# Softmax weights and the layer-norm work tile moved from SBUF into the PSUM bank of the id row, with a second exp and a new semaphore

A Trainium2 kernel in raw Bass, reviewed for correctness before it was run.

## The reference

~~~python
import numpy as np
import jax
import jax.numpy as jnp
def _softmax(x, axis=-1):
    return jax.nn.softmax(x, axis=axis)
def _gelu(x):
    return jax.nn.gelu(x, approximate=True)
def _silu(x):
    return jax.nn.silu(x)
def _sigmoid(x):
    return jax.nn.sigmoid(x)
def _layernorm(x, axis=-1, eps=1e-05):
    m = jnp.mean(x, axis=axis, keepdims=True)
    v = jnp.var(x, axis=axis, keepdims=True)
    return (x - m) / jnp.sqrt(v + eps)
def _scatter_add(tgt, idx, src, axis=0):
    return tgt.at[idx].add(src)
def _segment_sum(src, seg, n):
    return jax.ops.segment_sum(src, seg, n)
kernel_name = 'mk_gnn_resnorm_d1_gnn_r8_0db782'
def setup_inputs(seed: int=0):
    np.random.seed(seed)
    _w = jnp.asarray
    def _rec_inputs():
        import jax
        import jax.numpy as jnp
        _gk = jax.random.key(seed)
        x = -0.0001006 + 1 * jax.random.normal(jax.random.fold_in(_gk, 1), (6250, 96), jnp.float32)
        src = jax.random.randint(jax.random.fold_in(_gk, 2), (100000,), 0, 6250, jnp.int32)
        dst = jax.random.randint(jax.random.fold_in(_gk, 3), (100000,), 0, 6250, jnp.int32)
        _o = jnp.argsort(dst, stable=True)
        src = src[_o]
        dst = dst[_o]
        edge_attr_96 = 5.93493e-05 + 1.00006 * jax.random.normal(jax.random.fold_in(_gk, 11), (100000, 96), jnp.float32)
        return (x, src, dst, edge_attr_96)
    x, src, dst, edge_attr_96 = _rec_inputs()
    def _L0_gnn_setup():
        import jax, jax.numpy as jnp
        import numpy as np
        N_NODES = 6250
        N_EDGES = 100000
        IN_DIM = 96
        NUM_HEADS = 8
        HEAD_DIM = IN_DIM // NUM_HEADS
        key = jax.random.key(seed)
        ks = jax.random.split(key, 11)
        s = 1.0 / np.sqrt(IN_DIM)
        return {'x': jax.random.normal(ks[0], (N_NODES, IN_DIM), dtype=jnp.float32), 'edge_index': jax.random.randint(ks[1], (2, N_EDGES), 0, N_NODES, dtype=jnp.int64), 'edge_attr': jax.random.normal(ks[2], (N_EDGES, IN_DIM), dtype=jnp.float32), 'Wq': jax.random.normal(ks[3], (IN_DIM, IN_DIM), dtype=jnp.float32) * s, 'bq': jax.random.normal(ks[4], (IN_DIM,), dtype=jnp.float32) * s, 'Wk': jax.random.normal(ks[5], (IN_DIM, IN_DIM), dtype=jnp.float32) * s, 'bk': jax.random.normal(ks[6], (IN_DIM,), dtype=jnp.float32) * s, 'We': jax.random.normal(ks[7], (IN_DIM, IN_DIM), dtype=jnp.float32) * s, 'be': jax.random.normal(ks[8], (IN_DIM,), dtype=jnp.float32) * s, 'Wv': jax.random.normal(ks[9], (IN_DIM, IN_DIM), dtype=jnp.float32) * s, 'bv': jax.random.normal(ks[10], (IN_DIM,), dtype=jnp.float32) * s}
    _L0_gnn_all = _L0_gnn_setup()
    _L0_gnn_in = {k: v for k, v in _L0_gnn_all.items() if k in ('Wq', 'bq', 'Wk', 'bk', 'We', 'be', 'Wv', 'bv')}
    del _L0_gnn_all
    return {'x': x, 'src': src, 'dst': dst, 'edge_attr_96': edge_attr_96, 'L0_gnn_Wq': _L0_gnn_in['Wq'], 'L0_gnn_bq': _L0_gnn_in['bq'], 'L0_gnn_Wk': _L0_gnn_in['Wk'], 'L0_gnn_bk': _L0_gnn_in['bk'], 'L0_gnn_We': _L0_gnn_in['We'], 'L0_gnn_be': _L0_gnn_in['be'], 'L0_gnn_Wv': _L0_gnn_in['Wv'], 'L0_gnn_bv': _L0_gnn_in['bv']}
def reference(x, src, dst, edge_attr_96, L0_gnn_Wq, L0_gnn_bq, L0_gnn_Wk, L0_gnn_bk, L0_gnn_We, L0_gnn_be, L0_gnn_Wv, L0_gnn_bv):
    import jax
    import jax.numpy as jnp
    def _L0_gnn_ref(x, edge_index, edge_attr, Wq, bq, Wk, bk, We, be, Wv, bv):
        import jax, jax.numpy as jnp
        import numpy as np
        N_NODES = 6250
        N_EDGES = 100000
        IN_DIM = 96
        NUM_HEADS = 8
        HEAD_DIM = IN_DIM // NUM_HEADS
        N = x.shape[0]
        H, D = (NUM_HEADS, HEAD_DIM)
        Q_h = (x @ Wq + bq).reshape(N, H, D)
        K_h = (x @ Wk + bk).reshape(N, H, D)
        V_h = (x @ Wv + bv).reshape(N, H, D)
        E = (edge_attr @ We + be).reshape(-1, H, D)
        src_idx = edge_index[0]
        dst_idx = edge_index[1]
        src = K_h[src_idx]
        dest = Q_h[dst_idx]
        score = src * dest / jnp.sqrt(jnp.asarray(D, x.dtype))
        score = score * E
        score = jnp.exp(jnp.clip(score.sum(-1, keepdims=True), -5.0, 5.0))
        msg = V_h[src_idx] * score
        wV = jax.ops.segment_sum(msg, dst_idx, num_segments=N)
        Z = jax.ops.segment_sum(score, dst_idx, num_segments=N)
        h_out = wV / (Z + 1e-06)
        return h_out.reshape(N, H * D)
    edge_index = jnp.stack([src, dst])
    x = _layernorm(x + _L0_gnn_ref(x, edge_index, edge_attr_96, L0_gnn_Wq, L0_gnn_bq, L0_gnn_Wk, L0_gnn_bk, L0_gnn_We, L0_gnn_be, L0_gnn_Wv, L0_gnn_bv), axis=-1)
    return x
_drawn_inputs = setup_inputs
def setup_inputs(seed=0):
    import zlib
    import numpy as np
    out = dict(_drawn_inputs(seed))
    spreads = {}
    factors = {}
    for name, (base, spread) in spreads.items():
        noise = np.random.default_rng([zlib.crc32(name.encode()), seed]).standard_normal(out[name].shape)
        drawn = base * np.exp(spread * noise) if base else spread * noise
        out[name] = jnp.asarray(drawn.astype(out[name].dtype))
    for name, factor in factors.items():
        out[name] = (out[name] * factor).astype(out[name].dtype)
    return out
~~~

## The kernel before

This version passed the check below.

Parts that the change does not touch are left out, as marked.

~~~python
import concourse.bass as bass
from concourse import mybir
from contextlib import ExitStack
P = 128
N = 6250
E = 100000
D = 96
H = 8
HD = D // H
DA = D + 1
T = 8
GE = T * P
NB = 96
TAIL_TILES = (8, 4, 2)
NG = NB + len(TAIL_TILES)
NW = -(-N // P)
NR = (NW + 1) * P
ML = D + H
EPS_Z = 1e-6
EPS_LN = 1e-5
U = 8
CLOSE = 2 * U
TURNS = NB // U
XG = 4
KV_CHUNKS = (4, 6, 10, 10, 8, 6, 4, 2)
Q_CHUNKS = (10, 10, 10, 10, 5, 5)
OT = NW
QB = 5
QW = 42
QR = 3 * QW
PW = 104
LEFT = 20
BG = 4
NBLK = NB // BG + 1
BC = 3
BW = BC * P
BT = 2 * BG
QRING = 4
EAR = 4
RELR = 2 * BG
NX = NR + 4 * P
BLOCK_STEPS = 11
BLOCK_PLACES = {(0, 1): 0, (0, 2): 1, (0, 3): 2, (0, 4): 3, (0, 5): 4, (1, 0): 5, (1, 1): 6, (2, 0): 7, (2, 1): 8, (2, 2): 9,
# ... lines 44 to 48 left out
def gnn_program(nc, xT, xrows, src, dst_group, dst_tile, eaT, w_node, w_edge, out):
    f32, bf16, i32 = mybir.dt.float32, mybir.dt.bfloat16, mybir.dt.int32
    ALU, ACT, AX = mybir.AluOpType, mybir.ActivationFunctionType, mybir.AxisListType
    kv_table = nc.dram_tensor("kv_table", (NR, 2 * D), f32, kind="Internal").ap()
    q_table = nc.dram_tensor("q_table", (NR, 3 * D), bf16, kind="Internal").ap()
    rel_table = nc.dram_tensor("rel_table", (NG, GE), bf16, kind="Internal").ap()
    range_table = nc.dram_tensor("range_table", (2, NG, 2), f32, kind="Internal").ap()
    acc_table = nc.dram_tensor("acc_table", (NR, ML), f32, kind="Internal").ap()
    ctx = ExitStack()
    with ctx:
        def sb(name, shape, dt):
            return ctx.enter_context(nc.sbuf_tensor(name, shape, dt))
        def ps(name, shape, dt):
            return ctx.enter_context(nc.psum_tensor(name, shape, dt))
        sems = []
        def sem(name):
            sems.append(ctx.enter_context(nc.semaphore(name)))
# ... lines 66 to 99 left out
        node_id = sb("node_id", [P, 1], f32)
        node_row = sb("node_row", [P, P], f32)
        idx = sb("idx", [P, NG * T], i32)
        ea = sb("ea", [DA, EAR, GE], f32)
        qwin = sb("qwin", [P, QRING, 2, D], bf16)
        place = sb("place", [P, 2, T, PW], f32)
        q_rest = place[:].rearrange("p s t c -> p (s t c)")[:, 0:2 * QB * D].rearrange("p (b j d) -> p b j d", b=2, j=QB)
        qke = sb("qke", [P, T, D], f32)
        logit = sb("logit", [P, T * H], f32)
        clipped = sb("clipped", [P, 2, T * H], f32)
        msg = sb("msg", [P, 2, T, ML], f32)
        accT = sb("accT", [ML, 2, BW], f32)
        accs = sb("accs", [QW, ML], f32)
        xb = sb("xb", [P, 2, BC, D], f32)
        xlast = sb("xlast", [P, 1, D], f32)
        yb = sb("yb", [P, BC, D], f32)
        ob = sb("ob", [P, 2, BC, D], f32)
        rzb = sb("rzb", [P, 2, BC, H], f32)
        bn = sb("bn", [P, BC, 6], f32)
        stat = sb("stat", [P, BC, 2], f32)
        spread = sb("spread", [P, 6, BC], f32)
        psE = ps("psE", [P, 2, 512], f32)
        psQ = ps("psQ", [P, 2, 512], f32)
        psA = ps("psA", [P, 512], f32)
        psT = ps("psT", [P, 2, 512], f32)
        psI = ps("psI", [P, 512], f32)
        ps_ids = psI[:, 0:P]
        kv_banks = [psE[:, 0], psE[:, 1], psA[:], psT[:, 0]]
        turn_banks, conv_banks = [psE[:, 1], psT[:, 0], psQ[:, 0], psQ[:, 1]], [psA[:], psT[:, 1]]
        q_banks = [psQ[:, 0], psQ[:, 1], psT[:, 1], psE[:, 0]]
        w_in, we_in, dst_in, ones_set = sem("w_in"), sem("we_in"), sem("dst_in"), sem("ones_set")
        xt_in = [sem(f"xt_in{c}") for c in range(len(KV_CHUNKS))]
        ids_made, ids_up, zero_set = sem("ids_made"), sem("ids_up"), sem("zero_set")
        kv_mm, kv_up, kv_out = sem("kv_mm"), sem("kv_up"), sem("kv_out")
        q_mm, q_hi, q_r, q_mid, q_up = sem("q_mm"), sem("q_hi"), sem("q_r"), sem("q_mid"), sem("q_up")
        q_out = sem("q_out")
        range_up, range_out, range_in = sem("range_up"), sem("range_out"), sem("range_in")
        tables_chain, tables_up, rel_out = sem("tables_chain"), sem("tables_up"), sem("rel_out")
        idx_in, idx_rest_in = sem("idx_in"), sem("idx_rest_in")
        xg_in = [sem(f"xg_in{i}") for i in range(XG)]
        turned, turned_up, conv_mm, conv_up = sem("turned"), sem("turned_up"), sem("conv_mm"), sem("conv_up")
        kv_in = [sem(f"kv_in{i}") for i in range(U)]
        ea_in = [sem(f"ea_in{i}") for i in range(EAR)]
        rel_in = [sem(f"rel_in{i}") for i in range(RELR)]
        qwin_in = [sem(f"qwin_in{i}") for i in range(QRING)]
        block_up, block_turned = sem("block_up"), sem("block_turned")
        xb_in = [sem(f"xb_in{i}") for i in range(2)]
        xlast_in, ob_out = sem("xlast_in"), sem("ob_out")
        block_steps, block_root = sem("block_steps"), sem("block_root")
        stats_seen = sem("stats_seen")
        window_up, acc_out = sem("window_up"), sem("acc_out")
        e_done, q_done, sum_done = sem("e_done"), sem("q_done"), sem("sum_done")
        pick_done, place_done = sem("pick_done"), sem("place_done")
        e_up, qe_done, t_done = sem("e_up"), sem("qe_done"), sem("t_done")
        qke_done, logit_done = sem("qke_done"), sem("logit_done")
        clip_done, msg_done = sem("clip_done"), sem("msg_done")
        wt_done = sem("wt_done")
        last_root = sem("last_root")
        log_done, fin_done = sem("log_done"), sem("fin_done")
        loads_begun, stores_begun = sem("loads_begun"), sem("stores_begun")
        def column(at):
            return max(0, sum(tiles(n) for n in range(at - at % BG, at)) * T - LEFT)
        def tiles(at):
            return TAIL_TILES[at - NB] if at >= NB else T
        def engine_turns(eng, body, unrolled):
            if unrolled:
                for at in range(NG + 1):
                    body(at // U, at % U, at)
                return
            for at in range(2 * U):
                body(at // U, at % U, at)
            with eng.Fori(2, TURNS - 1) as r:
# ... lines 172 to 175 left out
        def edge_pass(first):
            def load_rel(sp, g, slot):
                sp.dma_start(rel[0:QR, slot],
                             rel_table[bass.ds(g, 1), :].broadcast_to([QR, GE])).then_inc(rel_in[slot], 16)
            def load_ea(sp, g, slot):
                sp.dma_start(ea[0:D, slot].unsqueeze(1),
                             eaT[bass.ds(g, 1)].rearrange("g d e -> d g e")).then_inc(ea_in[slot], 16)
            def window_rows(sp, g, count):
# ... lines 184 to 190 left out
            with nc.Block() as block:
                @block.sync
                def _(sp):
                    if first:
# ... lines 195 to 204 left out
                        for c, (tile, size) in enumerate(chunked(KV_CHUNKS)):
# ... lines 206 to 212 left out
                            if c == 2:
                                sp.wait_ge(range_out, 16)
                                sp.dma_start(ranges_all[:].rearrange("p m c -> p (m c)"),
                                             range_table.rearrange("m g h -> (m g h)").unsqueeze(0)
                                             .broadcast_to([P, 4 * NG])).then_inc(range_in, 16)
                    sp.wait_ge(tables_up, 1)
                    sp.dma_start(rel_table, rel_group[:]).then_inc(rel_out, 16)
# ... lines 220 to 246 left out
                    def store_rows(q, half, at):
                        base = sp.value_load(block_int[0:1, bass.ds(q, 1)], min_val=0, max_val=NR - P)
                        if at >= 3 * BG:
                            sp.wait_ge(ob_out, 16 * q)
                            sp.sem_inc(stores_begun, 1)
                        sp.wait_ge(fin_done, BC * q + BC)
                        sp.dma_start(out[bass.ds(base, BW), :].rearrange("(p t) d -> p (t d)", p=P),
                                     ob[:, half].rearrange("p t d -> p (t d)")).then_inc(ob_out, 16)
# ... lines 255 to 279 left out
                    if first:
# ... lines 281 to 283 left out
                        sp.wait_ge(ob_out, 16 * (NBLK - 1))
                        sp.wait_ge(fin_done, BC * (NBLK - 1) + 1)
                        sp.dma_start(out[bass.ds(base, P), :], ob[:, 0, 0]).then_inc(ob_out, 16)
                        sp.wait_ge(ob_out, 16 * NBLK)
# ... lines 288 to 293 left out
                def _(pool):
# ... lines 295 to 299 left out
                    def gathers(at):
                        if at >= U:
                            pool.wait_ge(msg_done, at - U + 1)
                        if first and at >= CLOSE:
                            pool.wait_ge(q_done, at - 1)
# ... lines 305 to 328 left out
                def _(pe):
                    if first:
                        pe.wait_ge(w_in, 16)
                        pe.wait_ge(ones_set, 1)
                        for c, (tile, size) in enumerate(chunked(KV_CHUNKS)):
                            pe.wait_ge(xt_in[c], 16)
                            nodes = xt[0:DA, tile * P:(tile + size) * P].rearrange("d (p t) -> d t p", t=size)
                            for t in range(0, size, 2):
                                n = (tile + t) // 2
                                if n >= 4:
                                    pe.wait_ge(kv_up, n - 3)
                                for j in range(2):
                                    last = nc.tensor.matmul(kv_banks[n % 4][:, j * 2 * D:(j + 1) * 2 * D],
                                                            nodes[:, t + j], wn[:, 0:2 * D],
                                                            start=True, stop=True)
                                last.then_inc(kv_mm, 1)
                        pe.wait_ge(kv_up, NR // P // 2)
                        for tile, size in chunked(Q_CHUNKS):
                            nodes = xt[0:DA, tile * P:(tile + size) * P].rearrange("d (p t) -> d t p", t=size)
                            for t in range(0, size, QB):
                                n = (tile + t) // QB
                                if n >= 4:
                                    pe.wait_ge(q_r, n - 3)
                                for j in range(QB):
                                    last = nc.tensor.matmul(q_banks[n % 4][:, j * D:(j + 1) * D],
                                                            nodes[:, t + j], wn[:, 2 * D:3 * D],
                                                            start=True, stop=True)
                                last.then_inc(q_mm, 1)
                        pe.wait_ge(we_in, 16)
                        pe.wait_ge(ones_set, 2)
                        pe.wait_ge(q_r, NR // P // QB)
                    def halves_of(at):
                        return [(h, min(GE // 2, tiles(at) * P - h * GE // 2)) for h in range(-(-tiles(at) * 2 // T))]
                    def edge_rows(r, k, at):
                        g = U * r + k
                        pe.wait_ge(ea_in[k % EAR], 16 * lap(r, k, EAR))
                        if at >= 1:
                            pe.wait_ge(qe_done, g)
                        for h, size in halves_of(at):
                            edge = h * GE // 2
# ... lines 369 to 371 left out
                    def query_rows(r, k, at):
                        g = U * r + k
                        pe.wait_ge(qwin_in[k % QRING], 32 * lap(r, k, QRING))
                        pe.wait_ge(pick_done, g + 1)
                        for h, size in halves_of(at):
                            last = nc.tensor.matmul(
# ... lines 378 to 380 left out
                    def to_rows(r, k, at):
                        g = U * r + k
                        pe.wait_ge(qe_done, g + 1)
                        for t in range(tiles(at)):
                            last = nc.tensor.transpose(psT[:, t % 2, t // 2 * D:(t // 2 + 1) * D],
                                                       qe[0:D, k % 2, t * P:(t + 1) * P], identity[0:D, 0:D])
                        last.then_inc(t_done, 1)
                    def turn_block(q, half, chunks):
                        pe.wait_ge(block_up, q + 1)
                        nodes = accT[:, half, 0:chunks * P].rearrange("f (p t) -> f t p", t=chunks)
                        for t in range(chunks):
                            last = nc.tensor.transpose(psA[:, t * ML:(t + 1) * ML], nodes[:, t], identity[0:ML, 0:ML])
                        last.then_inc(block_turned, 1)
                    def carry_column(q):
# ... lines 395 to 397 left out
                    def products(r, k, at):
                        g = U * r + k
                        if first and BG <= at < NG and at % BG == 0:
                            turn_block(U // BG * r + k // BG - 1, 1 - k // BG, BC)
                        if at + 1 < NG:
                            to_rows(r, k + 1, at + 1)
                        if at + 2 < NG:
                            edge_rows(r, k + 2, at + 2)
                            query_rows(r, k + 2, at + 2)
                        if at < NG:
                            s = k % 2
                            if first and at % BG == 0:
                                if at >= BG:
                                    pe.wait_ge(block_steps, BLOCK_STEPS * (U // BG) * r + BLOCK_STEPS * (k // BG - 1) + 3)
                                nc.tensor.matmul(psA[0:ML, 0:BW], blank[:, 0:ML], blank[:], start=True, stop=False)
                                if at >= BG:
                                    nc.tensor.matmul(psA[0:ML, 0:1], identity[0:ML, 0:ML],
                                                     accT[:, 1 - k // BG, bass.ds(carry_column(U // BG * r + k // BG), 1)],
                                                     start=False, stop=False)
                            pe.wait_ge(msg_done, g + 1)
                            for t in range(tiles(at)):
                                if first:
                                    off = column(at)
                                    opens, closes = False, t == tiles(at) - 1 and (at % BG == BG - 1 or at == NG - 1)
                                else:
                                    off = 0
                                    opens, closes = at == 0 and t == 0, at == NG - 1 and t == tiles(at) - 1
                                last = nc.tensor.matmul(psA[0:ML, off:off + PW], msg[:, s, t], place[:, s, t],
                                                        start=opens, stop=closes)
                            last.then_inc(sum_done, 1)
                    if first:
                        pe.wait_ge(ids_up, 2)
                        for n in range(2 * XG):
                            pe.wait_ge(xg_in[n // 2], 16 * T)
                            if n >= 4:
                                pe.wait_ge(turned_up, n - 3)
                            for t in range(4):
                                last = nc.tensor.transpose(turn_banks[n % 4][0:D, t * P:(t + 1) * P],
                                                           xg[:, n // 2, 4 * (n % 2) + t], identity[:])
                            last.then_inc(turned, 1)
                        def convert(g):
                            turned_x = xt[0:DA, g * GE:(g + 1) * GE]
                            for b in range(T // 2):
                                n = T // 2 * g + b
                                if n >= 2:
                                    pe.wait_ge(conv_up, n - 1)
                                for j in range(2):
                                    last = nc.tensor.matmul(conv_banks[n % 2][:, j * 2 * D:(j + 1) * 2 * D],
                                                            turned_x[:, (2 * b + j) * P:(2 * b + j + 1) * P],
                                                            wn[:, 0:2 * D], start=True, stop=True)
                                last.then_inc(conv_mm, 1)
                        pe.wait_ge(turned_up, 2 * XG)
                    edge_rows(0, 0, 0)
                    if first:
# ... lines 452 to 454 left out
                    if first:
                        pe.wait_ge(conv_up, T // 2 * XG)
                    to_rows(0, 0, 0)
                    edge_rows(0, 1, 1)
# ... lines 459 to 462 left out
                    else:
                        pe.wait_ge(block_up, 1)
                        nc.tensor.transpose(psA[0:QW, 0:ML], accT[:, 0, 0:QW], identity[0:ML, 0:ML]
                                            ).then_inc(block_turned, 1)
                @block.scalar
                def _(act):
# ... lines 469 to 476 left out
                    if first:
                        def leading(n):
                            act.wait_ge(q_mm, n + 1)
                            nc.scalar.activation(
                                q_parts[:, n * QB:(n + 1) * QB, 0],
                                q_banks[n % 4][:, 0:QB * D].rearrange("p (j f) -> p j f", j=QB), ACT.Copy,
                                scale=float(HD) ** -0.5).then_inc(q_hi, 1)
                        leading(0)
                        for n in range(NR // P // QB):
# ... lines 486 to 495 left out
                    def block_rstd(q, count):
                        act.wait_ge(block_steps, BLOCK_STEPS * q + 7)
                        nc.scalar.activation(spread[:, 1, 0:count], spread[:, 0, 0:count], ACT.Ln).then_inc(log_done, 1)
                        act.wait_ge(log_done, q + 1)
                        nc.scalar.activation(spread[:, 2, 0:count], spread[:, 1, 0:count], ACT.Exp, scale=-0.5
                                             ).then_inc(block_root, 1)
                    def edges_up(r, k, at):
                        g = U * r + k
                        edges = tiles(at) * P
                        act.wait_ge(e_done, g + 1)
                        if at >= 2:
                            act.wait_ge(t_done, g - 1)
                        nc.scalar.activation(qe[0:D, k % 2, 0:edges], psE[0:D].rearrange("d b e -> d (b e)")[:, 0:edges],
                                             ACT.Copy).then_inc(e_up, 1)
                    def weights(r, k, at):
                        g = U * r + k
                        if first and BG <= at < NG and at % BG == 0:
                            act.wait_ge(sum_done, g)
                            nc.scalar.activation(accT[:, 1 - k // BG], psA[0:ML, 0:BW], ACT.Copy).then_inc(block_up, 1)
                        if at < NG:
                            act.wait_ge(clip_done, g + 1)
                            nt = tiles(at)
                            if at >= 2:
                                act.wait_ge(sum_done, g - 1)
                            nc.scalar.activation(msg[:, k % 2, 0:nt, D:ML],
                                                 clipped[:, k % 2, 0:nt * H].rearrange("p (t h) -> p t h", t=nt),
                                                 ACT.Exp).then_inc(wt_done, 1)
                        if at + 2 < NG:
                            edges_up(r, k + 2, at + 2)
                        if first and BG <= at < NG and at % BG == 1:
                            block_rstd(U // BG * r + k // BG - 1, BC)
                    edges_up(0, 0, 0)
                    if first:
                        act.wait_ge(kv_out, 16 * len(KV_CHUNKS))
                        for n in range(T // 2 * XG):
                            act.wait_ge(conv_mm, n + 1)
                            nc.scalar.activation(
                                kv[:, 2 * n // T, 2 * n % T:2 * n % T + 2],
                                conv_banks[n % 2][:, 0:4 * D].rearrange("p (j f) -> p j f", j=2), ACT.Copy
                            ).then_inc(conv_up, 1)
                        act.wait_ge(conv_up, T // 2 * XG)
                    edges_up(0, 1, 1)
                    engine_turns(act, weights, first)
                    if first:
                        act.wait_ge(sum_done, NG)
                        nc.scalar.activation(accT[:, 0, 0:P], psA[0:ML, 0:P], ACT.Copy).then_inc(block_up, 1)
                        block_rstd(NBLK - 1, 1)
                    else:
                        act.wait_ge(sum_done, NG)
                        nc.scalar.activation(accT[:, 0, 0:QW], psA[0:ML, 0:QW], ACT.Copy).then_inc(block_up, 1)
                        act.wait_ge(block_turned, 1)
                        nc.scalar.activation(accs[:], psA[0:QW, 0:ML], ACT.Copy).then_inc(window_up, 1)
                @block.vector
                def _(dve):
                    chained = [0]
                    def link(ins):
                        chained[0] += 1
                        ins.then_inc(tables_chain, 1)
                        dve.wait_ge(tables_chain, chained[0])
                    if first:
                        nc.vector.memset(xt[D:DA, :], 1.0).then_inc(ones_set, 1)
                        dve.wait_ge(ids_made, 2)
                        nc.vector.tensor_copy(ps_ids, node_row[:]).then_inc(ids_up, 1)
                        nc.vector.tensor_scalar(identity[:], node_row[:], node_id[:], None, ALU.is_equal
                                                ).then_inc(ids_up, 1)
                        nc.vector.memset(blank[:], 0.0).then_inc(zero_set, 1)
                        nc.vector.memset(ea[D:DA], 1.0).then_inc(ones_set, 1)
                        dve.wait_ge(dst_in, 32)
                        halves = dstg[:].rearrange("g (h e) -> g h e", h=2)
                        nc.vector.tensor_reduce(ranges[:, 0:2], halves, AX.X, ALU.min)
                        nc.vector.tensor_scalar(third[:, 0:1], node_id[:], 171.0, None, ALU.mult)
                        link(nc.vector.scalar_tensor_tensor(out=dst_masked, in0=dstg[:], scalar=float(N),
                                                            in1=dstg[:], op0=ALU.is_lt, op1=ALU.mult))
                        nc.vector.tensor_scalar(third[:, 1:2], third[:, 0:1], 9, None, ALU.logical_shift_right)
                        link(nc.vector.tensor_reduce(ranges[:, 2:4], dst_masked.rearrange("g (h e) -> g h e", h=2),
                                                     AX.X, ALU.max))
                        nc.vector.tensor_copy(query_id[:], third[:, 1:2])
                        dve.sem_inc(range_up, 1)
# ... lines 574 to 594 left out
                        nc.vector.tensor_tensor(reach[:].rearrange("p (g h) -> p g h", h=2),
                                                highs.rearrange("p (g h) -> p g h", h=2),
                                                group_bases.unsqueeze(2).broadcast_to([P, NG, 2]), ALU.subtract)
                        nc.vector.tensor_tensor(lead[:], first_low, group_bases, ALU.subtract)
                        nc.vector.tensor_scalar(checks[:, 1:2], lows[:, 0:1], 0.0, None, ALU.is_le)
# ... lines 600 to 632 left out
                    else:
                        link(nc.vector.tensor_scalar(window[:], window[:], float(QW), None, ALU.add))
                        nc.vector.tensor_copy(block_int[:, 0:1], window[:])
                        nc.vector.tensor_copy(qbase_int[:], window[:].broadcast_to([P, 2 * NG]))
                        nc.vector.tensor_scalar(rel_tile[:], dstp[:], window[:], None, ALU.subtract)
                        link(nc.vector.tensor_copy(ranges[:, 4:6], window[0:NG, :].broadcast_to([NG, 2])))
                    for h in range(2):
                        half = slice(h * GE // 2, (h + 1) * GE // 2)
# ... lines 641 to 644 left out
                    if first:
                        def remainder(n):
# ... lines 647 to 649 left out
                            nc.vector.scalar_tensor_tensor(
                                out=q_rest[:, n % 2],
                                in0=q_banks[n % 4][:, 0:QB * D].rearrange("p (j f) -> p j f", j=QB),
                                scalar=float(HD) ** -0.5, in1=q_parts[:, n * QB:(n + 1) * QB, 0],
                                op0=ALU.mult, op1=ALU.subtract).then_inc(q_r, 1)
                        remainder(0)
                        for n in range(NR // P // QB):
# ... lines 657 to 660 left out
                                                    q_parts[:, n * QB:(n + 1) * QB, 1],
                                                    ALU.subtract).then_inc(q_up, 1)
                    def make_pick(r, k, at):
                        g = U * r + k
                        dve.wait_ge(rel_in[k % RELR], 16 * lap(r, k, RELR))
                        if at >= 2:
                            dve.wait_ge(q_done, g - 1)
                        nc.vector.tensor_scalar(pick[0:QR, k % 2], rel[0:QR, k % RELR], query_id[0:QR], None,
                                                ALU.is_equal).then_inc(pick_done, 1)
                    def make_place(r, k, at):
                        g = U * r + k
                        nt = tiles(at)
                        if at >= 2:
                            dve.wait_ge(sum_done, g - 1)
                        nc.vector.tensor_tensor(
                            place[:, k % 2, 0:nt], ps_ids[:, 0:PW].unsqueeze(1).broadcast_to([P, nt, PW]),
                            rel_tile[:, bass.ds(g * T, nt)].unsqueeze(2).broadcast_to([P, nt, PW]),
                            ALU.is_equal).then_inc(place_done, 1)
                    def make_qe(r, k, at):
                        g = U * r + k
                        edges = tiles(at) * P
                        dve.wait_ge(q_done, g + 1)
                        dve.wait_ge(e_up, g + 1)
                        nc.vector.tensor_tensor(
                            qe[0:D, k % 2, 0:edges], psQ[0:D].rearrange("d b e -> d (b e)")[:, 0:edges],
                            qe[0:D, k % 2, 0:edges], ALU.mult).then_inc(qe_done, 1)
                    def block_step(n, q, half, count, rows_in, lap_of_rows):
                        if n == 0:
                            dve.wait_ge(block_turned, q + 1)
                        elif n < BLOCK_STEPS:
                            dve.wait_ge(block_steps, BLOCK_STEPS * q + n)
                        sums = psA[:, 0:count * ML].rearrange("p (t f) -> p t f", t=count)
                        y, held, rz = yb[:, 0:count], slice(0, count), rzb[:, :, 0:count]
                        if n == 0:
                            last = nc.vector.tensor_scalar(rz[:, 0], sums[:, :, D:ML], EPS_Z, None, ALU.add)
                        if n == 1:
                            last = nc.vector.reciprocal(rz[:, 1], rz[:, 0])
                        if n == 2:
                            last = nc.vector.tensor_tensor(
                                y.rearrange("p t (h d) -> p t h d", h=H),
                                sums[:, :, 0:D].rearrange("p t (h d) -> p t h d", h=H),
                                rz[:, 1].unsqueeze(3).broadcast_to([P, count, H, HD]), ALU.mult)
                        if n == 3:
                            dve.wait_ge(rows_in, 16 * lap_of_rows)
                            last = nc.vector.tensor_tensor(y, y, xb[:, half] if count == BC else xlast[:], ALU.add)
                        if n == 4:
                            for t in range(count):
                                last = nc.vector.bn_stats(bn[:, t], yb[:, t])
                        if n == 5:
                            dve.sem_inc(stats_seen, 1)
# ... lines 711 to 714 left out
                        if n == 7:
                            dve.wait_ge(block_root, q + 1)
                            last = nc.vector.tensor_tensor(spread[:, 3, held], spread[:, 2, held], spread[:, 2, held],
                                                           ALU.mult)
                        if n == 8:
                            last = nc.vector.tensor_tensor(spread[:, 3, held], spread[:, 3, held], spread[:, 0, held],
# ... lines 721 to 724 left out
                        if n == 10:
                            last = nc.vector.tensor_tensor(spread[:, 5, held], spread[:, 2, held], spread[:, 4, held],
                                                           ALU.mult)
                        if n < BLOCK_STEPS:
                            last.then_inc(block_steps, 1)
                        else:
                            dve.wait_ge(block_steps, BLOCK_STEPS * q + BLOCK_STEPS)
                            for t in range(count):
                                nc.vector.tensor_scalar(ob[:, half, t], yb[:, t], stat[:, t, 0:1], spread[:, 5, t:t + 1],
                                                        ALU.subtract, ALU.mult).then_inc(fin_done, 1)
                    def arithmetic(r, k, at):
                        if at == NG:
                            return
                        g = U * r + k
                        s = k % 2
                        nt = tiles(at)
                        def between(place):
                            step = BLOCK_PLACES.get((at % BG, place))
                            if not first or at < BG or step is None:
                                return
                            if step == BLOCK_STEPS and at >= 3 * BG:
                                dve.wait_ge(ob_out, 16 * (U // BG) * r + 16 * (k // BG) - 32)
                            block_step(step, U // BG * r + k // BG - 1, 1 - k // BG, BC, xb_in[1 - k // BG], r + k // BG)
                        dve.wait_ge(t_done, g + 1)
                        if first and at < XG:
                            dve.wait_ge(conv_up, T // 2 * (k + 1))
                        else:
                            fills = r if first and k < XG else r + 1
                            dve.wait_ge(kv_in[k], 16 * (T * fills - (T - nt)))
                        by_bank = dict(b=2, t=nt // 2)
                        nc.vector.tensor_tensor(
                            qke[:, 0:nt].rearrange("p (t b) d -> p b t d", **by_bank),
                            psT[:, :, 0:nt // 2 * D].rearrange("p b (t d) -> p b t d", d=D),
                            kv[:, k, 0:nt, 0:D].rearrange("p (t b) d -> p b t d", **by_bank),
                            ALU.mult).then_inc(qke_done, 1)
                        if 0 < at < NG - 1:
                            make_qe(r, k + 1, at + 1)
                        between(0)
                        dve.wait_ge(qke_done, g + 1)
                        nc.vector.tensor_reduce(logit[:, 0:nt * H],
                                                qke[:, 0:nt].rearrange("p t (h d) -> p (t h) d", h=H), AX.X, ALU.add).then_inc(logit_done, 1)
                        between(1)
                        if at >= 2:
                            dve.wait_ge(wt_done, g - 1)
                        dve.wait_ge(logit_done, g + 1)
                        nc.vector.tensor_scalar(clipped[:, s, 0:nt * H], logit[:, 0:nt * H], -5.0, 5.0, ALU.max,
                                                ALU.min).then_inc(clip_done, 1)
                        between(2)
                        if at + 1 < NG:
                            make_place(r, k + 1, at + 1)
                        between(3)
                        if at >= 2:
                            dve.wait_ge(sum_done, g - 1)
                        dve.wait_ge(wt_done, g + 1)
                        nc.vector.tensor_tensor(
                            msg[:, s, 0:nt, 0:D].rearrange("p t (h d) -> p t h d", h=H),
                            kv[:, k, 0:nt, D:2 * D].rearrange("p t (h d) -> p t h d", h=H),
                            msg[:, s, 0:nt, D:ML].unsqueeze(3).broadcast_to([P, nt, H, HD]), ALU.mult).then_inc(msg_done, 1)
                        between(4)
                        if at == 0:
                            make_qe(r, k + 1, at + 1)
                        if at + 3 < NG:
                            make_pick(r, k + 3, at + 3)
                        between(5)
                    for g in range(2):
                        make_pick(0, g, g)
                    make_place(0, 0, 0)
                    make_qe(0, 0, 0)
                    make_pick(0, 2, 2)
                    engine_turns(dve, arithmetic, first)
                    if first:
                        for n in range(BLOCK_STEPS + 1):
                            block_step(n, NBLK - 1, 0, 1, xlast_in, 1)
        def next_pass():
            nc.all_engine_barrier(sems_to_clear=range(sems[0].num, sems[-1].num + 1))
        def all_outputs():
            hsum = q_parts[:].rearrange("p t s d -> p (t s d)").bitcast(f32)[:, 0:OT * ML]
            hsum = hsum.rearrange("p (t f) -> p t f", t=OT)
            rows = kv[:].rearrange("p s t f -> p (s t f)")
# ... lines 804 to 808 left out
            with nc.Block() as block:
# ... lines 810 to 823 left out
                def _(dve):
# ... lines 825 to 847 left out
                    nc.vector.tensor_tensor(y, y, st[:, 4].unsqueeze(2).broadcast_to([P, OT, D]),
                                            ALU.mult).then_inc(fin_done, 1)
        dst_stats = sb("dst_stats", [P, 5, OT], f32)
        edge_pass(True)
# ... lines 852 to 858 left out
def kernel(x, src, dst, edge_attr_96, L0_gnn_Wq, L0_gnn_bq, L0_gnn_Wk, L0_gnn_bk, L0_gnn_We, L0_gnn_be,
# ... lines 860 to 891 left out
    args = [nc.dram_tensor(n, a.shape, mybir.dt.from_np(a.dtype), kind="ExternalInput").ap()
            for n, a in arrays.items()]
    out = nc.dram_tensor("out", (NX, D), mybir.dt.float32, kind="ExternalOutput").ap()
# ... lines 895 to 898 left out
~~~

## The change

The change takes SBUF operands away from the busiest VectorE instructions, so that they leave the read interface shared with GpSimd free for descriptor generation. ScalarE now writes the exponentiated scores twice: once into a compact `weight` tile in PSUM that the message product reads, and once into the `D:ML` columns of `msg` for the normaliser sum. The layer-norm work tile `yb` also moves to PSUM. Both share the bank `psI` with the id row, which is cut from 128 to `PW` columns, and `z_done` reports the second exp to TensorE.

~~~diff
--- before.py
+++ after.py
@@ -111,9 +111,8 @@
         accT = sb("accT", [ML, 2, BW], f32)
         accs = sb("accs", [QW, ML], f32)
         xb = sb("xb", [P, 2, BC, D], f32)
         xlast = sb("xlast", [P, 1, D], f32)
-        yb = sb("yb", [P, BC, D], f32)
         ob = sb("ob", [P, 2, BC, D], f32)
         rzb = sb("rzb", [P, 2, BC, H], f32)
         bn = sb("bn", [P, BC, 6], f32)
         stat = sb("stat", [P, BC, 2], f32)
@@ -122,9 +121,11 @@
         psQ = ps("psQ", [P, 2, 512], f32)
         psA = ps("psA", [P, 512], f32)
         psT = ps("psT", [P, 2, 512], f32)
         psI = ps("psI", [P, 512], f32)
-        ps_ids = psI[:, 0:P]
+        ps_ids = psI[:, 0:PW]
+        weight = psI[:, PW:PW + T * H]
+        yb = psI[:, PW + T * H:PW + T * H + BC * D].rearrange("p (t d) -> p t d", t=BC)
         kv_banks = [psE[:, 0], psE[:, 1], psA[:], psT[:, 0]]
         turn_banks, conv_banks = [psE[:, 1], psT[:, 0], psQ[:, 0], psQ[:, 1]], [psA[:], psT[:, 1]]
         q_banks = [psQ[:, 0], psQ[:, 1], psT[:, 1], psE[:, 0]]
         w_in, we_in, dst_in, ones_set = sem("w_in"), sem("we_in"), sem("dst_in"), sem("ones_set")
@@ -152,9 +153,9 @@
         pick_done, place_done = sem("pick_done"), sem("place_done")
         e_up, qe_done, t_done = sem("e_up"), sem("qe_done"), sem("t_done")
         qke_done, logit_done = sem("qke_done"), sem("logit_done")
         clip_done, msg_done = sem("clip_done"), sem("msg_done")
-        wt_done = sem("wt_done")
+        wt_done, z_done = sem("wt_done"), sem("z_done")
         last_root = sem("last_root")
         log_done, fin_done = sem("log_done"), sem("fin_done")
         loads_begun, stores_begun = sem("loads_begun"), sem("stores_begun")
         def column(at):
@@ -413,8 +414,9 @@
                                 if at >= BG:
                                     nc.tensor.matmul(psA[0:ML, 0:1], identity[0:ML, 0:ML],
                                                      accT[:, 1 - k // BG, bass.ds(carry_column(U // BG * r + k // BG), 1)],
                                                      start=False, stop=False)
+                            pe.wait_ge(z_done, g + 1)
                             pe.wait_ge(msg_done, g + 1)
                             for t in range(tiles(at)):
                                 if first:
                                     off = column(at)
@@ -516,11 +518,13 @@
                             act.wait_ge(clip_done, g + 1)
                             nt = tiles(at)
                             if at >= 2:
                                 act.wait_ge(sum_done, g - 1)
+                            nc.scalar.activation(weight[:, 0:nt * H], clipped[:, k % 2, 0:nt * H],
+                                                 ACT.Exp).then_inc(wt_done, 1)
                             nc.scalar.activation(msg[:, k % 2, 0:nt, D:ML],
                                                  clipped[:, k % 2, 0:nt * H].rearrange("p (t h) -> p t h", t=nt),
-                                                 ACT.Exp).then_inc(wt_done, 1)
+                                                 ACT.Exp).then_inc(z_done, 1)
                         if at + 2 < NG:
                             edges_up(r, k + 2, at + 2)
                         if first and BG <= at < NG and at % BG == 1:
                             block_rstd(U // BG * r + k // BG - 1, BC)
@@ -554,9 +558,9 @@
                         dve.wait_ge(tables_chain, chained[0])
                     if first:
                         nc.vector.memset(xt[D:DA, :], 1.0).then_inc(ones_set, 1)
                         dve.wait_ge(ids_made, 2)
-                        nc.vector.tensor_copy(ps_ids, node_row[:]).then_inc(ids_up, 1)
+                        nc.vector.tensor_copy(ps_ids, node_row[:, 0:PW]).then_inc(ids_up, 1)
                         nc.vector.tensor_scalar(identity[:], node_row[:], node_id[:], None, ALU.is_equal
                                                 ).then_inc(ids_up, 1)
                         nc.vector.memset(blank[:], 0.0).then_inc(zero_set, 1)
                         nc.vector.memset(ea[D:DA], 1.0).then_inc(ones_set, 1)
@@ -672,9 +676,9 @@
                         nt = tiles(at)
                         if at >= 2:
                             dve.wait_ge(sum_done, g - 1)
                         nc.vector.tensor_tensor(
-                            place[:, k % 2, 0:nt], ps_ids[:, 0:PW].unsqueeze(1).broadcast_to([P, nt, PW]),
+                            place[:, k % 2, 0:nt], ps_ids.unsqueeze(1).broadcast_to([P, nt, PW]),
                             rel_tile[:, bass.ds(g * T, nt)].unsqueeze(2).broadcast_to([P, nt, PW]),
                             ALU.is_equal).then_inc(place_done, 1)
                     def make_qe(r, k, at):
                         g = U * r + k
@@ -764,9 +768,9 @@
                         nc.vector.tensor_reduce(logit[:, 0:nt * H],
                                                 qke[:, 0:nt].rearrange("p t (h d) -> p (t h) d", h=H), AX.X, ALU.add).then_inc(logit_done, 1)
                         between(1)
                         if at >= 2:
-                            dve.wait_ge(wt_done, g - 1)
+                            dve.wait_ge(z_done, g - 1)
                         dve.wait_ge(logit_done, g + 1)
                         nc.vector.tensor_scalar(clipped[:, s, 0:nt * H], logit[:, 0:nt * H], -5.0, 5.0, ALU.max,
                                                 ALU.min).then_inc(clip_done, 1)
                         between(2)
@@ -778,9 +782,10 @@
                         dve.wait_ge(wt_done, g + 1)
                         nc.vector.tensor_tensor(
                             msg[:, s, 0:nt, 0:D].rearrange("p t (h d) -> p t h d", h=H),
                             kv[:, k, 0:nt, D:2 * D].rearrange("p t (h d) -> p t h d", h=H),
-                            msg[:, s, 0:nt, D:ML].unsqueeze(3).broadcast_to([P, nt, H, HD]), ALU.mult).then_inc(msg_done, 1)
+                            weight[:, 0:nt * H].rearrange("p (t h) -> p t h", t=nt).unsqueeze(3)
+                            .broadcast_to([P, nt, H, HD]), ALU.mult).then_inc(msg_done, 1)
                         between(4)
                         if at == 0:
                             make_qe(r, k + 1, at + 1)
                         if at + 3 < NG:
~~~

## The check

The check is the build for the chip, then a run in the instruction-level simulator with its race detector on. The run must end, and the outputs must be finite and agree with the reference within bounds. The ways it can end:

A. it passes
B. a data race: two accesses to the same memory (SBUF, PSUM or DRAM) that nothing orders, a PSUM bank conflict among them
C. a semaphore race: a wait that different increments can meet, or an increment or clear that is not ordered with a wait and can change what the wait sees
D. deadlock or hang: instructions wait on each other for ever, whether the build finds the cycle, the simulator stops, or the run times out
E. NaN or inf turns up in an output or on the way
F. wrong values: finite, but they differ from the reference by more than the check allows
G. a read of memory that was never written or still holds another tile's data, or an access out of bounds
H. the build refuses the kernel: no space, an operand or instruction that the hardware rules do not allow, or a check of the builder such as low-precision accumulation
I. the chip stops the program with an error

## The review, before the run

**Space and layout.** `ps_ids` takes columns 0–103 of `psI`, `weight` takes 104–167 (T*H = 64), and `yb` takes 168–455 (3*96 = 288). The total of 456 fits in 512 and the byte ranges are disjoint. The banks are psE 2, psQ 2, psA 1, psT 2 and psI 1, so all eight are used and the new tiles had to share one.

**Operand rules.** Each changed VectorE instruction has at most one tensor input in PSUM:
- The msg product reads `kv` (SBUF) and `weight`.
- Step 2 reads `sums` (psA) and `rz` (SBUF).
- Step 3 reads `y` and `xb` or `xlast`.
- `make_place` reads `ps_ids` and `rel_tile`.

All PSUM writes are fp32. The new slices have the right shapes.

**Semaphore counts.** `wt_done` and `z_done` each rise once per group.
- PE waits `z_done, g + 1` and `msg_done, g + 1` before the sums, so both halves of `msg` are ready.
- `clipped` has two slots. DVE waits `z_done, g - 1` before refilling one, which covers both ScalarE reads from two groups earlier.
- No increment can meet a wait meant for another, and no cycle is added. The second exp depends on nothing new.

**Reuse of `weight` (one buffer).** ScalarE writes group g after `clip_done, g + 1`. Clip g follows msg g-1 in VectorE order, so the last reader has finished. The old code already relies on this in-order completion: PE reuses psT after `qe_done`, behind the `qke` product. The bytes are safe.

**Uninitialised reads.** `weight[:, 0:nt * H]` is written with the same `nt` before it is read. `yb` is written in step 2 before steps 3, 4 and 11. `ps_ids` is read only to `PW` in the visible code.

**Numerics.** The weights are the same Exp of the same `clipped` values in fp32.

**The bank itself.** Before the change the visible code lets only VectorE touch `psI`. Now ScalarE writes it through `nc.scalar.activation(weight[:, 0:nt * H], ...)`. The Trainium skill's "PSUM — Partial Sum Buffer" page says two engines in one bank and 32-partition quadrant at once collide even at disjoint columns, ScalarE against VectorE included. Every access here covers all 128 partitions, so ordering by bytes is not enough.

For group g, ScalarE is released by `act.wait_ge(clip_done, g + 1)`, plus `sum_done, g - 1` when `at >= 2`. VectorE, having issued that clip, goes on through `between(2)` to `make_place(r, k + 1, at + 1)`. That reads `ps_ids` from `psI`, and its only wait is `sum_done, g`, a PE count for groups up to g-1. VectorE does not reach `dve.wait_ge(wt_done, g + 1)` until after `make_place` and `between(3)`. Nothing orders the ScalarE write of `weight` against the VectorE read of `ps_ids`.

The windows also overlap in time. `make_place` covers 8*104 = 832 elements per partition, close to 0.9 µs at 0.96 GHz. The 64-element activation starts as soon as the clip is done. This happens at group 0, where `make_place(0, 1, 1)` has no wait at all, and again at nearly every group.

A second pair exists from the first block on. With `(0, 3): 2`, block step 2 runs in `between(3)` and writes `yb` into `psI`. It waits on `block_steps`, not on `wt_done`, so it is an unordered VectorE write beside ScalarE's write of `weight`.

The rest of the visible code keeps bank discipline. psA passes between PE, ScalarE and VectorE through `sum_done`, `block_up`, `block_turned` and `block_steps`. In the main loop psT and psQ are reused only after `qe_done`.

**Least trust:** the ScalarE write of `weight` against `make_place`. The remaining doubt is whether the detector applies the bank rule to ScalarE against VectorE when the bytes are disjoint. If it compared only bytes, this version would pass.

Chances: A 0.15, B 0.79, C 0.01, D 0.01, E 0.005, F 0.01, G 0.01, H 0.01, I 0.005.

Forecast: B

## The result

The version failed with a data race.

~~~text
PsumBankConflict: PSUM bank conflict (core 0): Activation WRITE(psI) and the earlier DVE READ(psI) both use PSUM bank 7, partitions 0-31, and nothing orders them: the earlier instruction is DVE instruction #79 and engine Activation is only synchronized with DVE instructions through #78. Two engines may not access one 2048-byte PSUM bank within the same 32-partition quadrant at the same time, reads included and whether or not their bytes overlap (here partitions 0-127 on DVE and 0-127 on Activation): the bank is one single-ported RAM per partition and the hardware does not arbitrate. On trn2 the NEFF runs to completion and NRT reports TRAINIUM_NC_ERROR_TYPE_PSUM_COLLISION (NRT_EXEC_COMPLETED_WITH_ERR, code 1004), a colliding read can return corrupted data and a colliding Activation or DVE write is mostly dropped; measured for every pairing of a PE write, an Activation read or write and a DVE read or write in one block, clean across quadrants and across banks. Order the two with a semaphore wait, or put them on different banks. (neuron-cc's scheduler fences such pairs, in a pass concourse does not run; Tile serializes the accesses to each PSUM bank.)
Prior Instruction I-11175 : DVE TensorTensor out=[dt.float32@place_set+832:[[1664, 128], [1, 832]]] in=[dt.float32@psI_set:[[512, 128], [0, 8], [1, 104]], dt.bfloat16@rel_tile_set+8:[[792, 128], [1, 8], [0, 104]]] op=AluOpType.is_equal  update:S[place_done]++1
Current Instruction I-10202 : ACT Activation wait:S[clip_done]>=1 out=[dt.float32@psI_set+104:[[512, 128], [1, 64]]] in=[dt.float32@clipped_set:[[128, 128], [1, 64]], 0, 1, 0] func=ActivationFunctionType.Exp  update:S[wt_done]++1
~~~

## The repair

A later version passed the same check. Against the failing version:

~~~diff
--- before.py
+++ after.py
@@ -117,20 +117,20 @@
         bn = sb("bn", [P, BC, 6], f32)
         stat = sb("stat", [P, BC, 2], f32)
         spread = sb("spread", [P, 6, BC], f32)
         psE = ps("psE", [P, 2, 512], f32)
         psQ = ps("psQ", [P, 2, 512], f32)
         psA = ps("psA", [P, 512], f32)
         psT = ps("psT", [P, 2, 512], f32)
         psI = ps("psI", [P, 512], f32)
         ps_ids = psI[:, 0:PW]
-        weight = psI[:, PW:PW + T * H]
-        yb = psI[:, PW + T * H:PW + T * H + BC * D].rearrange("p (t d) -> p t d", t=BC)
+        yb = psI[:, PW:PW + BC * D].rearrange("p (t d) -> p t d", t=BC)
+        weight = psI[:, PW + BC * D:PW + BC * D + T * H]
         kv_banks = [psE[:, 0], psE[:, 1], psA[:], psT[:, 0]]
         turn_banks, conv_banks = [psE[:, 1], psT[:, 0], psQ[:, 0], psQ[:, 1]], [psA[:], psT[:, 1]]
         q_banks = [psQ[:, 0], psQ[:, 1], psT[:, 1], psE[:, 0]]
         w_in, we_in, dst_in, ones_set = sem("w_in"), sem("we_in"), sem("dst_in"), sem("ones_set")
         xt_in = [sem(f"xt_in{c}") for c in range(len(KV_CHUNKS))]
         ids_made, ids_up, zero_set = sem("ids_made"), sem("ids_up"), sem("zero_set")
         kv_mm, kv_up, kv_out = sem("kv_mm"), sem("kv_up"), sem("kv_out")
         q_mm, q_hi, q_r, q_mid, q_up = sem("q_mm"), sem("q_hi"), sem("q_r"), sem("q_mid"), sem("q_up")
         q_out = sem("q_out")
@@ -148,19 +148,19 @@
         xlast_in, ob_out = sem("xlast_in"), sem("ob_out")
         block_steps, block_root = sem("block_steps"), sem("block_root")
         stats_seen = sem("stats_seen")
         window_up, acc_out = sem("window_up"), sem("acc_out")
         e_done, q_done, sum_done = sem("e_done"), sem("q_done"), sem("sum_done")
         pick_done, place_done = sem("pick_done"), sem("place_done")
         e_up, qe_done, t_done = sem("e_up"), sem("qe_done"), sem("t_done")
         qke_done, logit_done = sem("qke_done"), sem("logit_done")
         clip_done, msg_done = sem("clip_done"), sem("msg_done")
-        wt_done, z_done = sem("wt_done"), sem("z_done")
+        wt_done = sem("wt_done")
         last_root = sem("last_root")
         log_done, fin_done = sem("log_done"), sem("fin_done")
         loads_begun, stores_begun = sem("loads_begun"), sem("stores_begun")
         def column(at):
             return max(0, sum(tiles(n) for n in range(at - at % BG, at)) * T - LEFT)
         def tiles(at):
             return TAIL_TILES[at - NB] if at >= NB else T
         def engine_turns(eng, body, unrolled):
             if unrolled:
@@ -409,19 +409,18 @@
                             s = k % 2
                             if first and at % BG == 0:
                                 if at >= BG:
                                     pe.wait_ge(block_steps, BLOCK_STEPS * (U // BG) * r + BLOCK_STEPS * (k // BG - 1) + 3)
                                 nc.tensor.matmul(psA[0:ML, 0:BW], blank[:, 0:ML], blank[:], start=True, stop=False)
                                 if at >= BG:
                                     nc.tensor.matmul(psA[0:ML, 0:1], identity[0:ML, 0:ML],
                                                      accT[:, 1 - k // BG, bass.ds(carry_column(U // BG * r + k // BG), 1)],
                                                      start=False, stop=False)
-                            pe.wait_ge(z_done, g + 1)
                             pe.wait_ge(msg_done, g + 1)
                             for t in range(tiles(at)):
                                 if first:
                                     off = column(at)
                                     opens, closes = False, t == tiles(at) - 1 and (at % BG == BG - 1 or at == NG - 1)
                                 else:
                                     off = 0
                                     opens, closes = at == 0 and t == 0, at == NG - 1 and t == tiles(at) - 1
                                 last = nc.tensor.matmul(psA[0:ML, off:off + PW], msg[:, s, t], place[:, s, t],
@@ -513,23 +512,21 @@
                         g = U * r + k
                         if first and BG <= at < NG and at % BG == 0:
                             act.wait_ge(sum_done, g)
                             nc.scalar.activation(accT[:, 1 - k // BG], psA[0:ML, 0:BW], ACT.Copy).then_inc(block_up, 1)
                         if at < NG:
                             act.wait_ge(clip_done, g + 1)
                             nt = tiles(at)
                             if at >= 2:
                                 act.wait_ge(sum_done, g - 1)
-                            nc.scalar.activation(weight[:, 0:nt * H], clipped[:, k % 2, 0:nt * H],
-                                                 ACT.Exp).then_inc(wt_done, 1)
                             nc.scalar.activation(msg[:, k % 2, 0:nt, D:ML],
                                                  clipped[:, k % 2, 0:nt * H].rearrange("p (t h) -> p t h", t=nt),
-                                                 ACT.Exp).then_inc(z_done, 1)
+                                                 ACT.Exp).then_inc(wt_done, 1)
                         if at + 2 < NG:
                             edges_up(r, k + 2, at + 2)
                         if first and BG <= at < NG and at % BG == 1:
                             block_rstd(U // BG * r + k // BG - 1, BC)
                     edges_up(0, 0, 0)
                     if first:
                         act.wait_ge(kv_out, 16 * len(KV_CHUNKS))
                         for n in range(T // 2 * XG):
                             act.wait_ge(conv_mm, n + 1)
@@ -763,34 +760,33 @@
                             ALU.mult).then_inc(qke_done, 1)
                         if 0 < at < NG - 1:
                             make_qe(r, k + 1, at + 1)
                         between(0)
                         dve.wait_ge(qke_done, g + 1)
                         nc.vector.tensor_reduce(logit[:, 0:nt * H],
                                                 qke[:, 0:nt].rearrange("p t (h d) -> p (t h) d", h=H), AX.X, ALU.add).then_inc(logit_done, 1)
                         between(1)
                         if at >= 2:
-                            dve.wait_ge(z_done, g - 1)
+                            dve.wait_ge(wt_done, g - 1)
                         dve.wait_ge(logit_done, g + 1)
                         nc.vector.tensor_scalar(clipped[:, s, 0:nt * H], logit[:, 0:nt * H], -5.0, 5.0, ALU.max,
                                                 ALU.min).then_inc(clip_done, 1)
                         between(2)
                         if at + 1 < NG:
                             make_place(r, k + 1, at + 1)
                         between(3)
                         if at >= 2:
                             dve.wait_ge(sum_done, g - 1)
                         dve.wait_ge(wt_done, g + 1)
                         nc.vector.tensor_tensor(
                             msg[:, s, 0:nt, 0:D].rearrange("p t (h d) -> p t h d", h=H),
                             kv[:, k, 0:nt, D:2 * D].rearrange("p t (h d) -> p t h d", h=H),
-                            weight[:, 0:nt * H].rearrange("p (t h) -> p t h", t=nt).unsqueeze(3)
-                            .broadcast_to([P, nt, H, HD]), ALU.mult).then_inc(msg_done, 1)
+                            msg[:, s, 0:nt, D:ML].unsqueeze(3).broadcast_to([P, nt, H, HD]), ALU.mult).then_inc(msg_done, 1)
                         between(4)
                         if at == 0:
                             make_qe(r, k + 1, at + 1)
                         if at + 3 < NG:
                             make_pick(r, k + 3, at + 3)
                         between(5)
                     for g in range(2):
                         make_pick(0, g, g)
                     make_place(0, 0, 0)
~~~

## Which parts matter

Each of these was run through the same check:

- the repair without its part at lines 126 to 127 (from `weight = psI[:, PW:PW + T * H]`) of the failing version: passed the check
- the repair without its part at lines 157 to 157 (from `wt_done, z_done = sem("wt_done"), sem("z_done")`) of the failing version: passed the check
- only the part of the repair at lines 522 to 526 (from `nc.scalar.activation(weight[:, 0:nt * H], clipped[:, k % 2, 0:nt * H],`) of the failing version: read memory that it had not written, or went out of bounds ("RuntimeError: Attempt to read data for psum tensor psI (id: 5) accessed memory that's uninitialized")
- the repair without its part at lines 786 to 787 (from `weight[:, 0:nt * H].rearrange("p (t h) -> p t h", t=nt).unsqueeze(3)`) of the failing version: read memory that it had not written, or went out of bounds ("RuntimeError: Attempt to read data for psum tensor psI (id: 5) accessed memory that's uninitialized")
- only the part of the repair at lines 126 to 127 (from `weight = psI[:, PW:PW + T * H]`) of the failing version: failed with a data race, as before
- only the part of the repair at lines 418 to 418 (from `pe.wait_ge(z_done, g + 1)`) of the failing version: failed with a data race, as before

## Why

**The pair.** The change put two tiles with different users into one PSUM bank. `ps_ids = psI[:, 0:PW]` stays an operand of VectorE, while `weight = psI[:, PW:PW + T * H]` became an output of ScalarE. Their bytes are disjoint (columns 0 to 103 and 104 to 167), but both lie in bank 7 and both accesses cover partitions 0 to 127.

**Which trip.** The later instruction waits on `S[clip_done]>=1`, which is `act.wait_ge(clip_done, g + 1)` with g = 0. Its output, `psI_set+104` with 64 elements, is `weight[:, 0:nt * H]` with nt = 8.

The earlier instruction writes `place_set+832`. Slot 1 of `place` starts at 8 * 104 = 832. It reads `rel_tile_set+8`, and g * T = 8 gives g = 1. It is therefore `make_place(0, 1, 1)`, called from `arithmetic` in group 0.

**The order of events.** In group 0 VectorE issues the clip with `then_inc(clip_done, 1)`. `between(2)` does nothing because at < BG, so `make_place(r, k + 1, at + 1)` comes next. It has no wait, since its at is 1. VectorE reaches `dve.wait_ge(wt_done, g + 1)` only afterwards.

ScalarE is released by the clip alone. That fits the tool's count: Activation is synchronized through #78, and the read of `ps_ids` is #79. Nothing makes ScalarE wait for #79, and nothing makes #79 wait for the exp.

Later groups have the same gap. `make_place` for group g+1 waits only `sum_done, g`, which does not involve group g's exp. From the first block on, block step 2 in `between(3)` also writes `yb` into `psI` before the wait on `wt_done`. The tool stopped at the first pair, so no run shows these.

**What removes it.** Two parts of the repair do the work:
- Lines 522 to 526 delete the ScalarE exp into `weight`.
- Lines 786 to 787 make the message product read `msg[:, s, 0:nt, D:ML]` again.

In the printed code `psI` is then used by VectorE alone, whose instructions share one in-order queue. This is a cure, because the access that collided no longer exists. It also gives up the PSUM copy of the weights, while `yb` stays in PSUM.

The runs show that the two parts belong together. The first part alone reads uninitialized `psI`, and the whole repair without the second part fails the same way. In both cases the product still reads a `weight` that nothing writes.

**Consequences of the deletion.** The surviving exp now increments `wt_done`, so nothing increments `z_done`. The waits `pe.wait_ge(z_done, g + 1)` and `dve.wait_ge(z_done, g - 1)` would then never be met; the repair drops the first and turns the second back to `wt_done`. Removing the PE wait alone left the race as before. The repair that keeps either `z_done` wait was not run.

**What has nothing to do with it.** Moving `yb` and `weight` within the bank is idle: the repair passes without it, and that move alone still races. Dropping the name `z_done` at its declaration is tidying, since the repair passes without that part too.

**Not settled.** The two working parts plus the two changed waits, with nothing else, were not run as a set. Nor was a repair that keeps `weight` in PSUM and orders ScalarE behind the `psI` accesses of `make_place` and block step 2.

## On a chip

Harm on a chip is to be expected: the Trainium skill's "PSUM — Partial Sum Buffer" page reports that a ScalarE access and a VectorE access to one bank and quadrant at once raise `PSUM_COLLISION` (status 1004) even at disjoint columns, with colliding reads mostly returning wrong data and colliding writes mostly dropped, though a write that collided only with a read landed intact. Here the reported pair could spoil the `place` matrix; stale weights for the message product, or lost parts of `yb`, are a risk where block step 2 writes `yb` beside the exp. The overlap in time is likely because the end of the same clip releases both instructions, but no run on hardware is shown.

## The review in hindsight

The review was right in letter and place. The deciding step was to stop treating `weight` as a question of bytes. It first closed the byte hazard ("The bytes are safe"), then asked who else touches the bank, and found `ps_ids` in `make_place`.

It then laid the two instruction orders side by side. ScalarE is freed by `clip_done`, while VectorE passes `make_place` before it waits on `wt_done`. It even named the instruction the tool reported: "at group 0, where `make_place(0, 1, 1)` has no wait at all". The operand offsets 832 and 8 confirm that trip.

The doubt it kept, whether the detector applies the bank rule to disjoint bytes, was a fair one, and the tool message settles it: "whether or not their bytes overlap". Its second pair, `yb` written by block step 2, follows from the printed code but is not shown by any run. No real flaw stands out.

## What to carry to other kernels

When a tile moves from SBUF into a PSUM bank that already has tenants, list every engine that touches that bank and quadrant, not only the users of the new tile. Each pair of accesses on different engines needs an order, even for disjoint columns and even when one or both of them only read. A semaphore that hands over the data does not cover an unrelated instruction placed between its increment and the next wait. Moving a tile to other columns of the same bank changes nothing, as the partial run here shows.
